# A change to a kernel

A Trainium2 kernel in Tile for eight cores. Each change is traced through the code before it is run; then its result is given, and at the end why.

## The inputs

From the reference program:

~~~python
kernel_name = 'mk_conv_preact_d2_conv_nchw512_ab1c07'
_drawn_inputs = setup_float32
def setup_float32(seed: int = 0):
    np.random.seed(seed)
    _w = jnp.asarray
    def _rec_inputs():
        import jax
        import jax.numpy as jnp
        _gk = jax.random.key(0)
        x = -0.0002928 + 1 * jax.random.normal(jax.random.fold_in(_gk, 1), (8, 512, 32, 32), jnp.float32)
        return x
    x = _rec_inputs()
    def _L0_conv_setup():
        import jax, jax.numpy as jnp
        import numpy as np
        DIM = 512
        NUM_HEADS = 8
        KEY_DIM = 64
        VALUE_DIM = 64
        key = jax.random.key(0)
        k1, k2, k3, k4, k5 = jax.random.split(key, 5)
        s = DIM ** (-0.5)
        x = jax.random.normal(k1, (8, DIM, 32, 32), dtype=jnp.float32)
        query_proj = jax.random.normal(k2, (NUM_HEADS, KEY_DIM, DIM), dtype=jnp.float32) * s
        key_proj = jax.random.normal(k3, (DIM, KEY_DIM), dtype=jnp.float32) * s
        value_proj = jax.random.normal(k4, (DIM, VALUE_DIM), dtype=jnp.float32) * s
        out_proj = jax.random.normal(k5, (DIM, NUM_HEADS, VALUE_DIM), dtype=jnp.float32) * s
        return {'x': x, 'query_proj': query_proj, 'key_proj': key_proj, 'value_proj': value_proj, 'out_proj': out_proj}
    _L0_conv_all = _L0_conv_setup()
    _L0_conv_in = {k: v for k, v in _L0_conv_all.items() if k in ('query_proj', 'key_proj', 'value_proj', 'out_proj', )}
    del _L0_conv_all
    def _L1_conv_setup():
        import jax, jax.numpy as jnp
        import numpy as np
        key = jax.random.key(0)
        k1, k2, k3, k4, k5 = jax.random.split(key, 5)
        B, Cin, H, W = (64, 512, 28, 28)
        Cout, Rout, Rin, KH, KW = (512, 128, 128, 3, 3)
        scale = 0.05
        return {'x': jax.random.normal(k1, (B, Cin, H, W), dtype=jnp.float32), 'first_factor': jax.random.normal(k2, (Rin, Cin), dtype=jnp.float32) * scale, 'core_tensor': jax.random.normal(k3, (Rout, Rin, KH, KW), dtype=jnp.float32) * scale, 'last_factor': jax.random.normal(k4, (Cout, Rout), dtype=jnp.float32) * scale, 'bias': jax.random.normal(k5, (Cout,), dtype=jnp.float32) * scale}
    _L1_conv_all = _L1_conv_setup()
    _L1_conv_in = {k: v for k, v in _L1_conv_all.items() if k in ('first_factor', 'core_tensor', 'last_factor', 'bias', )}
    del _L1_conv_all
    return {
        "x": x,
        "L0_conv_query_proj": _L0_conv_in["query_proj"],
        "L0_conv_key_proj": _L0_conv_in["key_proj"],
        "L0_conv_value_proj": _L0_conv_in["value_proj"],
        "L0_conv_out_proj": _L0_conv_in["out_proj"],
        "L1_conv_first_factor": _L1_conv_in["first_factor"],
        "L1_conv_core_tensor": _L1_conv_in["core_tensor"],
        "L1_conv_last_factor": _L1_conv_in["last_factor"],
        "L1_conv_bias": _L1_conv_in["bias"],
    }
def setup_float32(seed=0):
    import zlib
    import numpy as np
    out = dict(_drawn_inputs(seed))
    spreads = {}
    factors = {}
    for name, (base, spread) in spreads.items():
        noise = np.random.default_rng([zlib.crc32(name.encode()), seed]).standard_normal(out[name].shape)
        drawn = base * np.exp(spread * noise) if base else spread * noise
        out[name] = jnp.asarray(drawn.astype(out[name].dtype))
    for name, factor in factors.items():
        out[name] = (out[name] * factor).astype(out[name].dtype)
    return out
def setup_inputs():
    return {k: jnp.asarray(v).astype(jnp.bfloat16) for k, v in setup_float32(0).items()}
~~~

## The kernel

This version passes the check below.

~~~python
import numpy as np
import ml_dtypes
import concourse.bass as bass
import concourse.tile as tile
from concourse import mybir
from concourse.libnrt import (
    PhysicalAddress,
    get_dma_mask_from_physical,
    logical_to_physical_core_id,
)
F32 = mybir.dt.float32
BF16 = mybir.dt.bfloat16
ACT = mybir.ActivationFunctionType
ALU = mybir.AluOpType
def input_shard_spec():
    return {"x": (("core_a", "core_b", "hbm"), None, None, None)}
def kernel(tc: tile.TileContext, ins: dict, outs: list) -> None:
    nc = tc.nc
    out = outs[0]
    x = ins["x"][0].rearrange("(t p) h w -> p t (h w)", p=128)
    wq = ins["L0_conv_query_proj"].rearrange("h k d -> (h k) d").rearrange("(c p) d -> p c d", p=128)
    wk = ins["L0_conv_key_proj"].rearrange("(t p) k -> p t k", p=128)
    wv = ins["L0_conv_value_proj"].rearrange("(t p) k -> p t k", p=128)
    wo = ins["L0_conv_out_proj"].rearrange("d h v -> d (h v)").rearrange("(t p) e -> p t e", p=128)
    ff = ins["L1_conv_first_factor"]
    core = ins["L1_conv_core_tensor"].rearrange("p q a b -> p q (a b)")
    lf = ins["L1_conv_last_factor"].rearrange("(t p) r -> p t r", p=128)
    bias = ins["L1_conv_bias"].rearrange("(t p) -> p t", p=128)
    ident_np = np.eye(128, dtype=np.float32).astype(ml_dtypes.bfloat16)
    group_np = np.kron(np.eye(8), np.full((16, 16), 1.0 / 16)).astype(np.float32)
    ident_d = nc.inline_tensor(ident_np, name="ident_c")
    group_d = nc.inline_tensor(group_np, name="group_c")
    with (
        tc.tile_pool(name="const", bufs=1) as cp,
        tc.tile_pool(name="pp", bufs=3) as pp,
        tc.tile_pool(name="small", bufs=4) as sp,
        tc.tile_pool(name="psS", bufs=2, space=bass.MemoryType.PSUM) as psS,
        tc.tile_pool(name="psO", bufs=1, space=bass.MemoryType.PSUM) as psO,
        tc.tile_pool(name="psM", bufs=2, space=bass.MemoryType.PSUM) as psM,
    ):
        fixed = tc.manual_schedule(engines={mybir.EngineType.PE})
        fixed.__enter__()
        nc.scalar.preload_act_table_set("natural_log_exp_and_others")
        res = cp.tile([128, 8, 4, 1024], BF16, name="res")
        collective = tc.collective(replica_groups=[list(range(8))], shared_outs=[res[:]], sems=4)
        cc_ = collective.__enter__()
        x_sb = cp.tile([128, 4, 1024], BF16, name="x_sb")
        for t in range(4):
            nc.sync.dma_start(out=x_sb[:, t, :], in_=x[:, t, :])
        ident = cp.tile([128, 128], BF16, name="ident")
        nc.scalar.dma_start(out=ident[:], in_=ident_d[:, :])
        group = cp.tile([128, 128], F32, name="group")
        nc.scalar.dma_start(out=group[:], in_=group_d[:, :])
        wq_n = cp.tile([128, 4, 512], BF16, name="wq_n")
        nc.scalar.dma_start(out=wq_n[:], in_=wq)
        wkk = cp.tile([128, 4, 128], BF16, name="wkk")
        nc.scalar.dma_start(out=wkk[:, :, 0:64], in_=wk)
        nc.scalar.dma_start(out=wkk[:, :, 64:128], in_=wk)
        wv_n = cp.tile([128, 4, 64], BF16, name="wv_n")
        nc.scalar.dma_start(out=wv_n[:], in_=wv)
        wo_n = cp.tile([128, 4, 512], BF16, name="wo_n")
        nc.sync.dma_start(out=wo_n[:], in_=wo)
        ff_n = cp.tile([128, 512], BF16, name="ff_n")
        nc.sync.dma_start(out=ff_n[:], in_=ff[:, :])
        core_n = cp.tile([128, 128, 9], BF16, name="core_n")
        nc.sync.dma_start(out=core_n[:], in_=core)
        lf_n = cp.tile([128, 4, 128], BF16, name="lf_n")
        nc.sync.dma_start(out=lf_n[:], in_=lf)
        bias_b = cp.tile([128, 4], BF16, name="bias_b")
        with nc.allow_non_contiguous_dma(reason="512 bias words"):
            nc.sync.dma_start(out=bias_b[:], in_=bias)
        bias_sb = cp.tile([128, 4], F32, name="bias_sb")
        nc.vector.tensor_copy(out=bias_sb[:], in_=bias_b[:])
        eps = cp.tile([128, 1], F32, name="eps")
        nc.vector.memset(eps[:], 1e-5)
        rpad = cp.tile([128, 34, 34], BF16, name="rpad")
        nc.gpsimd.memset(rpad[:], 0.0)
        v_sb = cp.tile([128, 8, 65], BF16, name="v_sb")
        nc.gpsimd.memset(v_sb[:], 1.0)
        shift = cp.tile([128, 1], F32, name="shift")
        nc.vector.memset(shift[:], 0.0)
        def group_norm_coeffs(stats, k, name):
            ps = psM.tile([128, k, 2], F32, name="ps_" + name, tag="m")
            nc.tensor.matmul(ps[:], lhsT=group[:], rhs=stats, start=True, stop=True)
            g = sp.tile([128, k, 2], F32, name="g_" + name)
            nc.vector.tensor_copy(out=g[:], in_=ps[:])
            var = sp.tile([128, k], F32, name="var_" + name)
            nc.vector.tensor_tensor(out=var[:], in0=g[:, :, 0], in1=g[:, :, 0], op=ALU.mult)
            nc.vector.tensor_tensor(out=var[:], in0=g[:, :, 1], in1=var[:], op=ALU.subtract)
            scale = sp.tile([128, k], F32, name="scale_" + name)
            nc.scalar.activation(out=scale[:], in_=var[:], func=ACT.Ln, bias=eps[:])
            nc.scalar.activation(out=scale[:], in_=scale[:], func=ACT.Exp, scale=-0.5)
            nbias = sp.tile([128, k], F32, name="nbias_" + name)
            nc.vector.scalar_tensor_tensor(
                out=nbias[:], in0=g[:, :, 0], scalar=-1.0, in1=scale[:], op0=ALU.mult, op1=ALU.mult
            )
            return scale, nbias
        def channel_stats(stats, t, src_halves, name):
            bn = sp.tile([128, 2, 6], F32, name="bn_" + name)
            for j in range(2):
                nc.vector.bn_stats(out=bn[:, j, :], in_=src_halves[j])
            mv = sp.tile([128, 2], F32, name="mv_" + name)
            nc.vector.bn_aggr(out=mv[:], in_=bn[:])
            nc.vector.tensor_copy(out=stats[:, t, 0:1], in_=mv[:, 0:1])
            nc.vector.scalar_tensor_tensor(
                out=stats[:, t, 1:2], in0=mv[:, 0:1], scalar=mv[:, 0:1], in1=mv[:, 1:2],
                op0=ALU.mult, op1=ALU.add,
            )
        wqT = cp.tile([128, 4, 512], BF16, name="wqT")
        for t in range(4):
            pt = psM.tile([128, 512], BF16, name="pt", tag="m")
            for c in range(4):
                nc.tensor.transpose(pt[:, c * 128:(c + 1) * 128], wq_n[:, c, t * 128:(t + 1) * 128], ident[:])
            nc.scalar.copy(out=wqT[:, t, :], in_=pt[:])
        stats1 = cp.tile([128, 4, 2], F32, name="stats1")
        for t in range(4):
            channel_stats(stats1, t, [x_sb[:, t, 0:512], x_sb[:, t, 512:1024]], "a")
        scale1, nbias1 = group_norm_coeffs(stats1[:], 4, "a")
        xn = cp.tile([128, 4, 1024], BF16, name="xn")
        for t in range(4):
            nc.vector.tensor_scalar(
                out=xn[:, t, :], in0=x_sb[:, t, :], scalar1=scale1[:, t:t + 1], scalar2=nbias1[:, t:t + 1],
                op0=ALU.mult, op1=ALU.add,
            )
        kk = cp.tile([128, 1024], BF16, name="kk")
        for j in range(2):
            pk = psM.tile([128, 512], F32, name="pk", tag="m")
            for t in range(4):
                nc.tensor.matmul(pk[:], lhsT=wkk[:, t, :], rhs=xn[:, t, j * 512:(j + 1) * 512], start=t == 0, stop=t == 3)
            nc.vector.tensor_copy(out=kk[:, j * 512:(j + 1) * 512], in_=pk[:])
        q_sb = cp.tile([128, 4, 1024], BF16, name="q_sb")
        def project_q(c, j):
            pq = psM.tile([128, 512], F32, name="pq", tag="m")
            for t in range(4):
                nc.tensor.matmul(
                    pq[:], lhsT=wqT[:, t, c * 128:(c + 1) * 128], rhs=xn[:, t, j * 512:(j + 1) * 512],
                    start=t == 0, stop=t == 3,
                )
            nc.vector.tensor_copy(out=q_sb[:, c, j * 512:(j + 1) * 512], in_=pq[:])
        project_q(0, 0)
        project_q(1, 0)
        pv = psM.tile([128, 8, 64], F32, name="pv", tag="m")
        for m in range(8):
            for t in range(4):
                nc.tensor.matmul(
                    pv[:, m, :], lhsT=xn[:, t, m * 128:(m + 1) * 128], rhs=wv_n[:, t, :], start=t == 0, stop=t == 3
                )
        nc.vector.tensor_copy(out=v_sb[:, :, 0:64], in_=pv[:])
        woT = cp.tile([128, 4, 512], BF16, name="woT")
        ffT = cp.tile([128, 4, 128], BF16, name="ffT")
        lfT = cp.tile([128, 4, 128], BF16, name="lfT")
        coreT = cp.tile([128, 9, 128], BF16, name="coreT")
        def transposed_weights(which):
            if which < 4:
                c = which
                pt = psM.tile([128, 512], BF16, name="ptw", tag="m")
                for t in range(4):
                    nc.tensor.transpose(pt[:, t * 128:(t + 1) * 128], wo_n[:, t, c * 128:(c + 1) * 128], ident[:])
                nc.vector.tensor_copy(out=woT[:, c, :], in_=pt[:])
            elif which == 4:
                pt = psM.tile([128, 512], BF16, name="ptf", tag="m")
                for t in range(4):
                    nc.tensor.transpose(pt[:, t * 128:(t + 1) * 128], ff_n[:, t * 128:(t + 1) * 128], ident[:])
                nc.vector.tensor_copy(out=ffT[:].rearrange("p t r -> p (t r)"), in_=pt[:])
            elif which == 5:
                pt = psM.tile([128, 512], BF16, name="ptl", tag="m")
                for t in range(4):
                    nc.tensor.transpose(pt[:, t * 128:(t + 1) * 128], lf_n[:, t, :], ident[:])
                nc.vector.tensor_copy(out=lfT[:].rearrange("p t r -> p (t r)"), in_=pt[:])
            else:
                first = (which - 6) * 3
                pt = psM.tile([128, 384], BF16, name="ptc", tag="m")
                for i in range(3):
                    nc.tensor.transpose(pt[:, i * 128:(i + 1) * 128], core_n[:, :, first + i], ident[:])
                nc.vector.tensor_copy(
                    out=coreT[:, first:first + 3, :].rearrange("p a q -> p (a q)"), in_=pt[:]
                )
        x1 = cp.tile([128, 4, 1024], BF16, name="x1")
        xn2 = cp.tile([128, 4, 1024], BF16, name="xn2")
        stats2 = cp.tile([128, 4, 2], F32, name="stats2")
        rpart = cp.tile([128, 1024], F32, name="rpart")
        steps = [(u, g, m) for u in range(4) for g in range(2) for m in range(8)]
        scores = {}
        later = {}
        def emit_scores(s):
            u, g, m = s
            ps = psS.tile([128, 2, 512], F32, name="ps")
            for cc in range(2):
                for e in range(2):
                    nc.tensor.matmul(
                        ps[:, e, cc * 256:(cc + 1) * 256],
                        lhsT=kk[e * 64:(e + 1) * 64, m * 128:(m + 1) * 128],
                        rhs=q_sb[e * 64:(e + 1) * 64, 2 * g + cc, u * 256:(u + 1) * 256], start=True, stop=True,
                    )
            scores[s] = ps
        def at_step(n, fn, *args):
            later.setdefault(min(n, len(steps)), []).append((fn, args))
        def run_later(n):
            for fn, args in later.pop(n, []):
                fn(*args)
        def transpose_o(o_sb, oT, g):
            pt = psM.tile([128, 512], BF16, name="pto", tag="m")
            for cc in range(2):
                for i in range(2):
                    nc.tensor.transpose(
                        pt[:, (cc * 2 + i) * 128:(cc * 2 + i + 1) * 128], o_sb[:, cc * 2 + i, :, :].rearrange("p e v -> p (e v)"), ident[:]
                    )
            nc.vector.tensor_copy(out=oT[:, 2 * g:2 * g + 2, :].rearrange("p c n -> p (c n)"), in_=pt[:])
        def project_out(oT, u, par):
            px = psM.tile([128, 512], F32, name="px", tag="m")
            for c in range(4):
                nc.tensor.matmul(px[:], lhsT=oT[:, c, par::2], rhs=woT[:, c, :], start=c == 0, stop=c == 3)
            cols = slice(par * 512, (par + 1) * 512)
            nc.vector.tensor_tensor(out=x1[:, u, cols], in0=px[:], in1=x_sb[:, u, cols], op=ALU.add)
        def norm2(u):
            channel_stats(stats2, u, [x1[:, u, 0:512], x1[:, u, 512:1024]], "b")
            scale2, nbias2 = group_norm_coeffs(stats2[:, u:u + 1, :], 1, "b")
            nc.vector.tensor_scalar(
                out=xn2[:, u, :], in0=x1[:, u, :], scalar1=scale2[:, 0:1], scalar2=nbias2[:, 0:1],
                op0=ALU.mult, op1=ALU.add,
            )
        def partial_r(j):
            pr = psM.tile([128, 512], F32, name="prp", tag="m")
            for t in range(3):
                nc.tensor.matmul(pr[:], lhsT=ffT[:, t, :], rhs=xn2[:, t, j * 512:(j + 1) * 512], start=t == 0, stop=t == 2)
            nc.vector.tensor_copy(out=rpart[:, j * 512:(j + 1) * 512], in_=pr[:])
        weights = list(range(9))
        at_step(0, project_q, 2, 0)
        at_step(1, project_q, 3, 0)
        for c in range(4):
            at_step(18 + 2 * c, project_q, c, 1)
        for w in range(9):
            at_step(3 + w + (w > 4), transposed_weights, w)
        at_step(60, partial_r, 0)
        at_step(62, partial_r, 1)
        oT = po = None
        emit_scores(steps[0])
        for n, s in enumerate(steps):
            u, g, m = s
            if m == 0:
                if g == 0:
                    oT = pp.tile([128, 4, 256], BF16, name="oT", bufs=2)
                po = psO.tile([128, 2, 512], F32, name="po")
            p = pp.tile([128, 2, 512], BF16, name="p")
            nc.scalar.activation(out=p[:], in_=scores.pop(s)[:], func=ACT.Exp, bias=shift[:])
            if n + 1 < len(steps):
                emit_scores(steps[n + 1])
            run_later(n)
            for e in range(2):
                for i in range(4):
                    nc.tensor.matmul(
                        po[:, e, i * 65:(i + 1) * 65], lhsT=p[:, e, i * 128:(i + 1) * 128], rhs=v_sb[:, m, :],
                        start=m == 0 and i == 0, stop=m == 7 and i == 3, skip_group_check=True,
                    )
            if m == 7:
                po4 = po[:, :, 0:260].rearrange("p e (i v) -> p e i v", v=65)
                rec = sp.tile([128, 2, 4], F32, name="rec")
                nc.vector.reciprocal(out=rec[:], in_=po4[:, :, :, 64])
                o_sb = pp.tile([128, 4, 2, 64], BF16, name="o_sb", bufs=2)
                nc.vector.tensor_tensor(
                    out=o_sb[:].rearrange("p i e v -> p e i v"), in0=po4[:, :, :, 0:64],
                    in1=rec[:].unsqueeze(3).to_broadcast([128, 2, 4, 64]), op=ALU.mult,
                )
                at_step(n + 2, transpose_o, o_sb, oT, g)
                if g == 1:
                    at_step(n + 4, project_out, oT, u, 0)
                    at_step(n + 5, project_out, oT, u, 1)
                    at_step(n + 8, norm2, u)
        for n in sorted(later):
            run_later(n)
        for j in range(2):
            pr = psM.tile([128, 512], F32, name="pr", tag="m")
            nc.tensor.matmul(pr[:], lhsT=ffT[:, 3, :], rhs=xn2[:, 3, j * 512:(j + 1) * 512], start=True, stop=True)
            nc.vector.tensor_tensor(
                out=rpad[:, 1 + 16 * j:17 + 16 * j, 1:33], in0=pr[:].rearrange("p (a b) -> p a b", b=32),
                in1=rpart[:, j * 512:(j + 1) * 512].rearrange("p (a b) -> p a b", b=32), op=ALU.add,
            )
        y_sb = cp.tile([128, 1024], BF16, name="y_sb")
        for j in range(2):
            py = psM.tile([128, 512], F32, name="py", tag="m")
            for a in range(9):
                dy, dx = a // 3, a % 3
                nc.tensor.matmul(
                    py[:], lhsT=coreT[:, a, :], rhs=rpad[:, 16 * j + dy:16 * j + dy + 16, dx:dx + 32],
                    start=a == 0, stop=a == 8,
                )
            nc.scalar.copy(out=y_sb[:, j * 512:(j + 1) * 512], in_=py[:])
        mine = [cp.tile([128, 1024], BF16, name=f"mine{d}") for d in range(4)]
        for d in range(4):
            for j in range(2):
                pz = psM.tile([128, 512], F32, name="pz", tag="m")
                nc.tensor.matmul(
                    pz[:], lhsT=lfT[:, d, :], rhs=y_sb[:, j * 512:(j + 1) * 512], start=True, stop=True
                )
                nc.vector.scalar_tensor_tensor(
                    out=mine[d][:, j * 512:(j + 1) * 512], in0=pz[:], scalar=bias_sb[:, d:d + 1],
                    in1=x1[:, d, j * 512:(j + 1) * 512], op0=ALU.add, op1=ALU.add,
                )
        fixed.__exit__(None, None, None)
        for d in range(4):
            for arm in tc.SwitchCoreId([mybir.EngineType.Pool, mybir.EngineType.SP, mybir.EngineType.Activation], n=256):
                rank = arm.logical % 8
                base = arm.logical - rank
                phys0 = logical_to_physical_core_id(base, arm.node_id_4)
                if rank == 0:
                    if d == 0:
                        cc_.wait_entry_barrier(synchronizes=[res[:]])
                    total = 0
                    for r in range(1, 8):
                        src = logical_to_physical_core_id(base + r, arm.node_id_4)
                        total += bin(get_dma_mask_from_physical(src, phys0)).count("1")
                    nc.sync.dma_start(
                        out=out[0, d * 128:(d + 1) * 128].rearrange("p h w -> p (h w)"), in_=mine[d][:]
                    )
                    cc_.wait_inc(cc_.sems[d], total, acquire=[res[:, :, d, :]])
                    for r in range(1, 8):
                        eng = nc.sync if r % 2 else nc.scalar
                        eng.dma_start(
                            out=out[r, d * 128:(d + 1) * 128].rearrange("p h w -> p (h w)"),
                            in_=res[:, r, d, :],
                        )
                else:
                    pa = PhysicalAddress.from_phys(phys0)
                    cc_.remote_dma(
                        res[:, rank, d, :], mine[d][:], remote_sem=cc_.sems[d], pid=pa.pnc, routing_id=pa.rid,
                        dma_engine_mask=get_dma_mask_from_physical(arm.pa.phys, phys0),
                    )
        collective.__exit__(None, None, None)
~~~

## The check

Each version is built for the chip and then run in the instruction-level simulator with its race detector on. The run must end, and the outputs must be finite and agree with the reference within bounds. A version can fail by a data race, a semaphore race, a deadlock, NaN or inf, wrong values, a read of memory that it has not written, or a refusal by the build. The simulator fills memory that was never written with NaN and refuses most reads of bytes that still belong to an earlier tile. Tile gives a tile its slot at its first write; tiles of one tag take their slots in the order in which the code first writes them, while other ready work may be reordered; a deadlock over slots is found when the kernel is built.

## Change 1, to the kernel above

~~~diff
--- before.py
+++ after.py
@@ -45,56 +45,41 @@
         collective = tc.collective(replica_groups=[list(range(8))], shared_outs=[res[:]], sems=4)
         cc_ = collective.__enter__()
         x_sb = cp.tile([128, 4, 1024], BF16, name="x_sb")
-        for t in range(4):
+        for t in (0, 2):
             nc.sync.dma_start(out=x_sb[:, t, :], in_=x[:, t, :])
+            nc.scalar.dma_start(out=x_sb[:, t + 1, :], in_=x[:, t + 1, :])
+        wq_n = cp.tile([128, 4, 512], BF16, name="wq_n")
+        nc.sync.dma_start(out=wq_n[:], in_=wq)
         ident = cp.tile([128, 128], BF16, name="ident")
-        nc.scalar.dma_start(out=ident[:], in_=ident_d[:, :])
+        nc.gpsimd.dma_start(out=ident[:], in_=ident_d[:, :])
         group = cp.tile([128, 128], F32, name="group")
-        nc.scalar.dma_start(out=group[:], in_=group_d[:, :])
-        wq_n = cp.tile([128, 4, 512], BF16, name="wq_n")
-        nc.scalar.dma_start(out=wq_n[:], in_=wq)
+        nc.gpsimd.dma_start(out=group[:], in_=group_d[:, :])
         wkk = cp.tile([128, 4, 128], BF16, name="wkk")
-        nc.scalar.dma_start(out=wkk[:, :, 0:64], in_=wk)
-        nc.scalar.dma_start(out=wkk[:, :, 64:128], in_=wk)
+        nc.sync.dma_start(out=wkk[:, :, 0:64], in_=wk)
         wv_n = cp.tile([128, 4, 64], BF16, name="wv_n")
-        nc.scalar.dma_start(out=wv_n[:], in_=wv)
+        nc.sync.dma_start(out=wv_n[:], in_=wv)
         wo_n = cp.tile([128, 4, 512], BF16, name="wo_n")
         nc.sync.dma_start(out=wo_n[:], in_=wo)
         ff_n = cp.tile([128, 512], BF16, name="ff_n")
         nc.sync.dma_start(out=ff_n[:], in_=ff[:, :])
+        lf_n = cp.tile([128, 4, 128], BF16, name="lf_n")
+        nc.sync.dma_start(out=lf_n[:], in_=lf)
         core_n = cp.tile([128, 128, 9], BF16, name="core_n")
         nc.sync.dma_start(out=core_n[:], in_=core)
-        lf_n = cp.tile([128, 4, 128], BF16, name="lf_n")
-        nc.sync.dma_start(out=lf_n[:], in_=lf)
         bias_b = cp.tile([128, 4], BF16, name="bias_b")
         with nc.allow_non_contiguous_dma(reason="512 bias words"):
             nc.sync.dma_start(out=bias_b[:], in_=bias)
-        bias_sb = cp.tile([128, 4], F32, name="bias_sb")
-        nc.vector.tensor_copy(out=bias_sb[:], in_=bias_b[:])
         eps = cp.tile([128, 1], F32, name="eps")
         nc.vector.memset(eps[:], 1e-5)
+        shift = cp.tile([128, 1], F32, name="shift")
+        nc.vector.memset(shift[:], 0.0)
+        v_sb = cp.tile([128, 8, 65], BF16, name="v_sb")
+        nc.gpsimd.memset(v_sb[:, :, 64:65], 1.0)
         rpad = cp.tile([128, 34, 34], BF16, name="rpad")
         nc.gpsimd.memset(rpad[:], 0.0)
-        v_sb = cp.tile([128, 8, 65], BF16, name="v_sb")
-        nc.gpsimd.memset(v_sb[:], 1.0)
-        shift = cp.tile([128, 1], F32, name="shift")
-        nc.vector.memset(shift[:], 0.0)
-        def group_norm_coeffs(stats, k, name):
-            ps = psM.tile([128, k, 2], F32, name="ps_" + name, tag="m")
-            nc.tensor.matmul(ps[:], lhsT=group[:], rhs=stats, start=True, stop=True)
-            g = sp.tile([128, k, 2], F32, name="g_" + name)
-            nc.vector.tensor_copy(out=g[:], in_=ps[:])
-            var = sp.tile([128, k], F32, name="var_" + name)
-            nc.vector.tensor_tensor(out=var[:], in0=g[:, :, 0], in1=g[:, :, 0], op=ALU.mult)
-            nc.vector.tensor_tensor(out=var[:], in0=g[:, :, 1], in1=var[:], op=ALU.subtract)
-            scale = sp.tile([128, k], F32, name="scale_" + name)
-            nc.scalar.activation(out=scale[:], in_=var[:], func=ACT.Ln, bias=eps[:])
-            nc.scalar.activation(out=scale[:], in_=scale[:], func=ACT.Exp, scale=-0.5)
-            nbias = sp.tile([128, k], F32, name="nbias_" + name)
-            nc.vector.scalar_tensor_tensor(
-                out=nbias[:], in0=g[:, :, 0], scalar=-1.0, in1=scale[:], op0=ALU.mult, op1=ALU.mult
-            )
-            return scale, nbias
+        nc.gpsimd.tensor_copy(out=wkk[:, :, 64:128], in_=wkk[:, :, 0:64])
+        bias_sb = cp.tile([128, 4], F32, name="bias_sb")
+        nc.gpsimd.tensor_copy(out=bias_sb[:], in_=bias_b[:])
         def channel_stats(stats, t, src_halves, name):
             bn = sp.tile([128, 2, 6], F32, name="bn_" + name)
             for j in range(2):
@@ -106,82 +91,130 @@
                 out=stats[:, t, 1:2], in0=mv[:, 0:1], scalar=mv[:, 0:1], in1=mv[:, 1:2],
                 op0=ALU.mult, op1=ALU.add,
             )
+        def channel_stats_act(stats, t, src, name):
+            junk = pp.tile([128, 1024], BF16, name="junk_" + name, bufs=1)
+            nc.scalar.activation(
+                out=junk[:], in_=src, func=ACT.Square, scale=1.0 / 32.0, accum_out=stats[:, t, 1:2]
+            )
+            junk2 = pp.tile([128, 1024], BF16, name="junk2_" + name, bufs=1)
+            nc.scalar.activation(
+                out=junk2[:], in_=src, func=ACT.Copy, scale=1.0 / 1024.0, accum_out=stats[:, t, 0:1]
+            )
+        def group_norm_coeffs(stats, k, name):
+            ps = psM.tile([128, k, 2], F32, name="ps_" + name, tag="m")
+            nc.tensor.matmul(ps[:], lhsT=group[:], rhs=stats, start=True, stop=True)
+            mean = sp.tile([128, k], F32, name="mean_" + name)
+            nc.vector.tensor_copy(out=mean[:], in_=ps[:, :, 0])
+            var = sp.tile([128, k], F32, name="var_" + name)
+            nc.vector.tensor_tensor(out=var[:], in0=mean[:], in1=mean[:], op=ALU.mult)
+            nc.vector.tensor_tensor(out=var[:], in0=ps[:, :, 1], in1=var[:], op=ALU.subtract)
+            scale = sp.tile([128, k], F32, name="scale_" + name)
+            nc.scalar.activation(out=scale[:], in_=var[:], func=ACT.Ln, bias=eps[:])
+            nc.scalar.activation(out=scale[:], in_=scale[:], func=ACT.Exp, scale=-0.5)
+            return mean, scale
+        stats1 = cp.tile([128, 4, 2], F32, name="stats1")
+        channel_stats(stats1, 0, [x_sb[:, 0, 0:512], x_sb[:, 0, 512:1024]], "a")
+        channel_stats_act(stats1, 1, x_sb[:, 1, :], "a")
+        for t in (2, 3):
+            channel_stats(stats1, t, [x_sb[:, t, 0:512], x_sb[:, t, 512:1024]], "a")
         wqT = cp.tile([128, 4, 512], BF16, name="wqT")
+        pq16 = psS.tile([128, 4, 512], BF16, name="ps")
         for t in range(4):
-            pt = psM.tile([128, 512], BF16, name="pt", tag="m")
             for c in range(4):
-                nc.tensor.transpose(pt[:, c * 128:(c + 1) * 128], wq_n[:, c, t * 128:(t + 1) * 128], ident[:])
-            nc.scalar.copy(out=wqT[:, t, :], in_=pt[:])
-        stats1 = cp.tile([128, 4, 2], F32, name="stats1")
-        for t in range(4):
-            channel_stats(stats1, t, [x_sb[:, t, 0:512], x_sb[:, t, 512:1024]], "a")
-        scale1, nbias1 = group_norm_coeffs(stats1[:], 4, "a")
+                nc.tensor.transpose(pq16[:, t, c * 128:(c + 1) * 128], wq_n[:, c, t * 128:(t + 1) * 128], ident[:])
+        nc.scalar.copy(out=wqT[:, 0:2, :], in_=pq16[:, 0:2, :])
+        nc.scalar.copy(out=wqT[:, 2:4, :], in_=pq16[:, 2:4, :])
+        mean1, scale1 = group_norm_coeffs(stats1[:], 4, "a")
+        nbias1 = sp.tile([128, 4], F32, name="nbias1")
+        nc.vector.scalar_tensor_tensor(
+            out=nbias1[:], in0=mean1[:], scalar=-1.0, in1=scale1[:], op0=ALU.mult, op1=ALU.mult
+        )
+        woT = cp.tile([128, 4, 512], BF16, name="woT")
+        ffT = cp.tile([128, 4, 128], BF16, name="ffT")
+        lfT = cp.tile([128, 4, 128], BF16, name="lfT")
+        coreT = cp.tile([128, 9, 128], BF16, name="coreT")
+        po16 = psS.tile([128, 4, 512], BF16, name="ps")
+        for c in range(4):
+            for t in range(4):
+                nc.tensor.transpose(po16[:, c, t * 128:(t + 1) * 128], wo_n[:, t, c * 128:(c + 1) * 128], ident[:])
+        nc.scalar.copy(out=woT[:], in_=po16[:])
         xn = cp.tile([128, 4, 1024], BF16, name="xn")
         for t in range(4):
             nc.vector.tensor_scalar(
-                out=xn[:, t, :], in0=x_sb[:, t, :], scalar1=scale1[:, t:t + 1], scalar2=nbias1[:, t:t + 1],
-                op0=ALU.mult, op1=ALU.add,
+                out=xn[:, t, 0:512], in0=x_sb[:, t, 0:512], scalar1=mean1[:, t:t + 1], scalar2=scale1[:, t:t + 1],
+                op0=ALU.subtract, op1=ALU.mult,
+            )
+        for t in range(4):
+            nc.vector.tensor_scalar(
+                out=xn[:, t, 512:1024], in0=x_sb[:, t, 512:1024], scalar1=mean1[:, t:t + 1],
+                scalar2=scale1[:, t:t + 1], op0=ALU.subtract, op1=ALU.mult,
             )
         kk = cp.tile([128, 1024], BF16, name="kk")
-        for j in range(2):
+        q_sb = cp.tile([128, 4, 1024], BF16, name="q_sb")
+        def project_k(j):
             pk = psM.tile([128, 512], F32, name="pk", tag="m")
             for t in range(4):
                 nc.tensor.matmul(pk[:], lhsT=wkk[:, t, :], rhs=xn[:, t, j * 512:(j + 1) * 512], start=t == 0, stop=t == 3)
+                if t < 3:
+                    yield
             nc.vector.tensor_copy(out=kk[:, j * 512:(j + 1) * 512], in_=pk[:])
-        q_sb = cp.tile([128, 4, 1024], BF16, name="q_sb")
+        def project_q_pair(g, u):
+            pq = psM.tile([128, 2, 256], F32, name="pq", tag="m")
+            for i in range(2):
+                for t in range(4):
+                    c = 2 * g + i
+                    nc.tensor.matmul(
+                        pq[:, i, :], lhsT=wqT[:, t, c * 128:(c + 1) * 128], rhs=xn[:, t, u * 256:(u + 1) * 256],
+                        start=t == 0, stop=t == 3,
+                    )
+                    if t % 2 == 1 and (i, t) != (1, 3):
+                        yield
+            nc.vector.tensor_copy(out=q_sb[:, 2 * g:2 * g + 2, u * 256:(u + 1) * 256], in_=pq[:])
         def project_q(c, j):
-            pq = psM.tile([128, 512], F32, name="pq", tag="m")
+            pq = psM.tile([128, 512], F32, name="pqj", tag="m")
             for t in range(4):
                 nc.tensor.matmul(
                     pq[:], lhsT=wqT[:, t, c * 128:(c + 1) * 128], rhs=xn[:, t, j * 512:(j + 1) * 512],
                     start=t == 0, stop=t == 3,
                 )
+                if t < 3:
+                    yield
             nc.vector.tensor_copy(out=q_sb[:, c, j * 512:(j + 1) * 512], in_=pq[:])
-        project_q(0, 0)
-        project_q(1, 0)
-        pv = psM.tile([128, 8, 64], F32, name="pv", tag="m")
-        for m in range(8):
-            for t in range(4):
-                nc.tensor.matmul(
-                    pv[:, m, :], lhsT=xn[:, t, m * 128:(m + 1) * 128], rhs=wv_n[:, t, :], start=t == 0, stop=t == 3
-                )
-        nc.vector.tensor_copy(out=v_sb[:, :, 0:64], in_=pv[:])
-        woT = cp.tile([128, 4, 512], BF16, name="woT")
-        ffT = cp.tile([128, 4, 128], BF16, name="ffT")
-        lfT = cp.tile([128, 4, 128], BF16, name="lfT")
-        coreT = cp.tile([128, 9, 128], BF16, name="coreT")
-        def transposed_weights(which):
-            if which < 4:
-                c = which
-                pt = psM.tile([128, 512], BF16, name="ptw", tag="m")
+        def project_v(half):
+            pv = psM.tile([128, 4, 64], F32, name="pv", tag="m")
+            for i in range(4):
+                m = half * 4 + i
                 for t in range(4):
-                    nc.tensor.transpose(pt[:, t * 128:(t + 1) * 128], wo_n[:, t, c * 128:(c + 1) * 128], ident[:])
-                nc.vector.tensor_copy(out=woT[:, c, :], in_=pt[:])
-            elif which == 4:
-                pt = psM.tile([128, 512], BF16, name="ptf", tag="m")
+                    nc.tensor.matmul(
+                        pv[:, i, :], lhsT=xn[:, t, m * 128:(m + 1) * 128], rhs=wv_n[:, t, :],
+                        start=t == 0, stop=t == 3,
+                    )
+                if i < 3:
+                    yield
+            nc.vector.tensor_copy(out=v_sb[:, half * 4:half * 4 + 4, 0:64], in_=pv[:])
+        def run(gen):
+            for _ in gen:
+                pass
+        def conv_weights(part):
+            if part == 0:
+                pt = psO.tile([128, 9, 128], BF16, name="po")
+                for i in range(9):
+                    nc.tensor.transpose(pt[:, i, :], core_n[:, :, i], ident[:])
+                nc.vector.tensor_copy(out=coreT[:], in_=pt[:])
+            else:
+                src, dst = (ff_n, ffT) if part == 1 else (lf_n, lfT)
+                pt = psM.tile([128, 4, 128], BF16, name="ptw", tag="m")
                 for t in range(4):
-                    nc.tensor.transpose(pt[:, t * 128:(t + 1) * 128], ff_n[:, t * 128:(t + 1) * 128], ident[:])
-                nc.vector.tensor_copy(out=ffT[:].rearrange("p t r -> p (t r)"), in_=pt[:])
-            elif which == 5:
-                pt = psM.tile([128, 512], BF16, name="ptl", tag="m")
-                for t in range(4):
-                    nc.tensor.transpose(pt[:, t * 128:(t + 1) * 128], lf_n[:, t, :], ident[:])
-                nc.vector.tensor_copy(out=lfT[:].rearrange("p t r -> p (t r)"), in_=pt[:])
-            else:
-                first = (which - 6) * 3
-                pt = psM.tile([128, 384], BF16, name="ptc", tag="m")
-                for i in range(3):
-                    nc.tensor.transpose(pt[:, i * 128:(i + 1) * 128], core_n[:, :, first + i], ident[:])
-                nc.vector.tensor_copy(
-                    out=coreT[:, first:first + 3, :].rearrange("p a q -> p (a q)"), in_=pt[:]
-                )
+                    sl = src[:, t * 128:(t + 1) * 128] if part == 1 else src[:, t, :]
+                    nc.tensor.transpose(pt[:, t, :], sl, ident[:])
+                nc.vector.tensor_copy(out=dst[:], in_=pt[:])
+            yield
         x1 = cp.tile([128, 4, 1024], BF16, name="x1")
         xn2 = cp.tile([128, 4, 1024], BF16, name="xn2")
         stats2 = cp.tile([128, 4, 2], F32, name="stats2")
         rpart = cp.tile([128, 1024], F32, name="rpart")
         steps = [(u, g, m) for u in range(4) for g in range(2) for m in range(8)]
         scores = {}
-        later = {}
         def emit_scores(s):
             u, g, m = s
             ps = psS.tile([128, 2, 512], F32, name="ps")
@@ -193,48 +226,73 @@
                         rhs=q_sb[e * 64:(e + 1) * 64, 2 * g + cc, u * 256:(u + 1) * 256], start=True, stop=True,
                     )
             scores[s] = ps
-        def at_step(n, fn, *args):
-            later.setdefault(min(n, len(steps)), []).append((fn, args))
-        def run_later(n):
-            for fn, args in later.pop(n, []):
-                fn(*args)
         def transpose_o(o_sb, oT, g):
             pt = psM.tile([128, 512], BF16, name="pto", tag="m")
             for cc in range(2):
                 for i in range(2):
                     nc.tensor.transpose(
-                        pt[:, (cc * 2 + i) * 128:(cc * 2 + i + 1) * 128], o_sb[:, cc * 2 + i, :, :].rearrange("p e v -> p (e v)"), ident[:]
+                        pt[:, (cc * 2 + i) * 128:(cc * 2 + i + 1) * 128],
+                        o_sb[:, cc * 2 + i, :, :].rearrange("p e v -> p (e v)"), ident[:]
                     )
             nc.vector.tensor_copy(out=oT[:, 2 * g:2 * g + 2, :].rearrange("p c n -> p (c n)"), in_=pt[:])
+            yield
         def project_out(oT, u, par):
             px = psM.tile([128, 512], F32, name="px", tag="m")
             for c in range(4):
                 nc.tensor.matmul(px[:], lhsT=oT[:, c, par::2], rhs=woT[:, c, :], start=c == 0, stop=c == 3)
+                if c < 3:
+                    yield
             cols = slice(par * 512, (par + 1) * 512)
             nc.vector.tensor_tensor(out=x1[:, u, cols], in0=px[:], in1=x_sb[:, u, cols], op=ALU.add)
         def norm2(u):
             channel_stats(stats2, u, [x1[:, u, 0:512], x1[:, u, 512:1024]], "b")
-            scale2, nbias2 = group_norm_coeffs(stats2[:, u:u + 1, :], 1, "b")
+            mean2, scale2 = group_norm_coeffs(stats2[:, u:u + 1, :], 1, "b")
             nc.vector.tensor_scalar(
-                out=xn2[:, u, :], in0=x1[:, u, :], scalar1=scale2[:, 0:1], scalar2=nbias2[:, 0:1],
-                op0=ALU.mult, op1=ALU.add,
-            )
+                out=xn2[:, u, :], in0=x1[:, u, :], scalar1=mean2[:, 0:1], scalar2=scale2[:, 0:1],
+                op0=ALU.subtract, op1=ALU.mult,
+            )
+            yield
         def partial_r(j):
             pr = psM.tile([128, 512], F32, name="prp", tag="m")
             for t in range(3):
                 nc.tensor.matmul(pr[:], lhsT=ffT[:, t, :], rhs=xn2[:, t, j * 512:(j + 1) * 512], start=t == 0, stop=t == 2)
+                if t < 2:
+                    yield
             nc.vector.tensor_copy(out=rpart[:, j * 512:(j + 1) * 512], in_=pr[:])
-        weights = list(range(9))
-        at_step(0, project_q, 2, 0)
-        at_step(1, project_q, 3, 0)
+        queue = []
+        def add_extra(gen, ready, deadline):
+            queue.append([False, ready, deadline, gen])
+        def run_extras(n, budget):
+            while queue:
+                due = any(item[2] <= n for item in queue)
+                if budget <= 0 and not due:
+                    return
+                open_items = [item for item in queue if item[0]]
+                if not open_items:
+                    open_items = [item for item in queue if item[1] <= n]
+                if not open_items:
+                    return
+                item = min(open_items, key=lambda it: it[2])
+                item[0] = True
+                budget -= 1
+                if next(item[3], "end") == "end":
+                    queue.remove(item)
+        run(project_k(0))
+        run(project_q_pair(0, 0))
+        emit_scores(steps[0])
+        emit_scores(steps[1])
+        run(project_v(0))
+        run(project_k(1))
+        add_extra(project_v(1), 0, 2)
+        add_extra(project_q_pair(1, 0), 0, 5)
+        add_extra(conv_weights(1), 1, 17)
+        add_extra(conv_weights(2), 1, 18)
+        add_extra(project_q_pair(0, 1), 0, 13)
+        add_extra(project_q_pair(1, 1), 0, 21)
         for c in range(4):
-            at_step(18 + 2 * c, project_q, c, 1)
-        for w in range(9):
-            at_step(3 + w + (w > 4), transposed_weights, w)
-        at_step(60, partial_r, 0)
-        at_step(62, partial_r, 1)
+            add_extra(project_q(c, 1), 0, 29 if c < 2 else 37)
+        run(conv_weights(0))
         oT = po = None
-        emit_scores(steps[0])
         for n, s in enumerate(steps):
             u, g, m = s
             if m == 0:
@@ -243,9 +301,8 @@
                 po = psO.tile([128, 2, 512], F32, name="po")
             p = pp.tile([128, 2, 512], BF16, name="p")
             nc.scalar.activation(out=p[:], in_=scores.pop(s)[:], func=ACT.Exp, bias=shift[:])
-            if n + 1 < len(steps):
-                emit_scores(steps[n + 1])
-            run_later(n)
+            if n + 2 < len(steps):
+                emit_scores(steps[n + 2])
             for e in range(2):
                 for i in range(4):
                     nc.tensor.matmul(
@@ -261,13 +318,17 @@
                     out=o_sb[:].rearrange("p i e v -> p e i v"), in0=po4[:, :, :, 0:64],
                     in1=rec[:].unsqueeze(3).to_broadcast([128, 2, 4, 64]), op=ALU.mult,
                 )
-                at_step(n + 2, transpose_o, o_sb, oT, g)
+                add_extra(transpose_o(o_sb, oT, g), n + 2, n + 5)
                 if g == 1:
-                    at_step(n + 4, project_out, oT, u, 0)
-                    at_step(n + 5, project_out, oT, u, 1)
-                    at_step(n + 8, norm2, u)
-        for n in sorted(later):
-            run_later(n)
+                    add_extra(project_out(oT, u, 0), n + 3, n + 12)
+                    add_extra(project_out(oT, u, 1), n + 4, n + 13)
+                    add_extra(norm2(u), n + 5, n + 15)
+                    if u == 2:
+                        add_extra(partial_r(0), n + 12, n + 100)
+                        add_extra(partial_r(1), n + 12, n + 101)
+            run_extras(n, 1)
+        run_extras(1000, 1000)
+        assert not queue
         for j in range(2):
             pr = psM.tile([128, 512], F32, name="pr", tag="m")
             nc.tensor.matmul(pr[:], lhsT=ffT[:, 3, :], rhs=xn2[:, 3, j * 512:(j + 1) * 512], start=True, stop=True)
~~~

### Trace

1. Hunks in order.
 - Loads: `x_sb` split over sync and scalar; `ident`, `group` moved to gpsimd; `wkk[:, :, 64:128]` becomes a gpsimd copy; `bias_sb` is cast on gpsimd; the `v_sb` memset shrinks to column 64.
 - Statistics: new `channel_stats_act` for t=1; `group_norm_coeffs` returns `mean, scale`.
 - Weights: `pq16` and `po16` in psS, `conv_weights(0)` in psO, parts 1 and 2 in psM tag "m".
 - `xn` is written in halves with subtract and mult. Projections become generators.
 - Scores run two steps ahead. `at_step` gives way to `queue` and `run_extras`.

2. Loads. Does every byte have a writer? `for t in (0, 2)` loads t and t+1, so planes 0 to 3. `wkk[:, :, 0:64]` comes by DMA and `nc.gpsimd.tensor_copy(out=wkk[:, :, 64:128], in_=wkk[:, :, 0:64])` fills the rest, SBUF to SBUF, so the GpSimd ban on PSUM is not touched. `bias_sb` reads `bias_b`, also SBUF. The copy follows its DMA by a dependency on the same tile, not by queue order. Covered.

3. `v_sb`: column 64 is set by `memset(v_sb[:, :, 64:65], 1.0)`; columns 0:64 of m=0..3 come from `run(project_v(0))`, and m=4..7 only from the queued `project_v(1)`. Whether that is traced before step 4 reads m=4 is settled in step 7.

4. Statistics for t=1. Square with scale 1/32 sums (x/32)² = x²/1024 over 1024 elements: E[x²] goes to `stats[:, t, 1:2]`. Copy with scale 1/1024 sums to the mean in `0:1`. That matches what `channel_stats` writes: the mean, and mean² + variance. The Trainium skill's activation-table page says the accumulator adds the fp32 results, so the bf16 `junk` output costs no accuracy, and `stats1` is F32. Whether `accum_out` replaces the old contents is not printed; its ordinary meaning is a fresh sum. A small residual risk stays here.

5. `group_norm_coeffs`: `in0=ps[:, :, 1]` with `in1=var[:]` is one PSUM tensor input, which VectorE allows. var = E[x²] − mean²; scale = exp(−0.5 ln(var+eps)). The new `tensor_scalar` gives (x − mean)·scale, equal to the old x·scale − mean·scale. `norm2` uses the same form with k=1. `nbias1` is written and never read, which harms nothing.

6. PSUM. psS holds two slots of [128,2,512] F32, 4096 B each, four banks; `pq16` and `po16` are [128,4,512] BF16, also 4096 B, under name "ps". psO: [128,9,128] BF16 is 2304 B inside the 4096 B slot under "po". psM has two banks. The total is 8 of 8 if the given name serves as the tag; were the Python variable's name used, `pq16` would ask for banks that do not exist. The explicit `name="ps"` and `name="po"` indicate the former. Transposes are 256 B each: in `coreT`'s tile i=7 ends at 2048 and i=8 starts in the next bank, so none straddles. All slots here are written whole or only read where written, as `pt[:]` covers exactly 9×128.

7. The queue, by hand. `project_v(1)` takes four `next` calls: n=0 one, n=1 one, n=2 is due (`item[2] <= n`), so the third and fourth run there. Its copy is traced at the end of step 2; step 4 reads m=4. `project_q_pair(1, 0)`, deadline 5: n=3, n=4, the remaining two at n=5. `emit_scores(steps[8])`, the first with g=1, runs at n=6. Step 3's question closes here too.

8. Later q columns. `project_q_pair(0, 1)` writes 256:512 for c=0,1: n=6 to 9; step 16 is emitted at n=14. `transpose_o` from n=7 runs at n=10 and 11. `conv_weights(1)` takes 12 and 13, `conv_weights(2)` 14 and 15. `project_q_pair(1, 1)` takes 16 to 19; step 24 is emitted at n=22. At n=20 the (0,1) transpose is due and completes. `project_out(oT,0,0)` takes 21 to 24, parity 1 takes 25 to 28, then the due (1,0) transpose also completes at 28. At n=29 both `project_q(0, 1)` and `project_q(1, 1)` are due and finish; step 32 is emitted at n=30. `project_q(2,1)` takes 31 to 34; `project_q(3,1)` is forced at n=37; step 40 is emitted at n=38. Every column of `q_sb` precedes its reader.

9. Order inside each u: deadlines 5, 12, 13, 15 after the g=1 step keep transpose, the two projections, then `norm2`. For u=2 (n=47): transpose 49–50, projections 51–58, the next g=0 transpose 59–60, `norm2(2)` 61–62. `partial_r(0)` opens at n=63 and reads `xn2` planes 0..2, all written; `ffT` was written at n=12. In `run_extras(1000, 1000)` all items are due: `partial_r(0)` ends, then the last transpose (68), projections (75, 76), `norm2(3)` (78), `partial_r(1)`. The queue empties, so `assert not queue` holds.

10. Slots. Could an open generator holding a psM slot block another? `open_items` is preferred, so only one is open at once, and its slot is freed by a copy that needs only earlier PE work. psS: score tiles 0 and 1 wait for the ACT copies of `pq16` and `po16`, whose transposes precede them in the fixed PE order. In the loop `emit_scores(steps[n + 2])` reuses the slot freed by Exp n, which needs scores n, already issued. `conv_weights(0)` releases "po" through its `coreT` copy before the first AV matmul. `oT` and `o_sb` with two buffers: the third `o_sb` is at n=23, its predecessor read at n=10; the fourth at n=31, read at n=20; `oT` of u=2 follows the last u=0 read at n=28. No cycle.

11. Accumulation. In `pq` the group i=0 finishes before i=1 starts in that bank, and `pv` runs its four groups in turn; a later start clears bits, not data, and no earlier group resumes. Between yields the other PE work goes to other banks. In psO the first AV matmul of each e, with start, clears its own one of the two banks that the transposes used. kk: steps 0 and 1 need columns 0:256 from `project_k(0)`; m=4 is emitted at n=2, after `run(project_k(1))`.

12. `woT` is filled before the loop from `po16` with the index order `[:, c, t*128]` as formerly; `lfT` and `coreT` keep their layouts. The remote sends and semaphores are untouched, and the new gpsimd DMAs write tiles that Tile tracks. SBUF grows by about 4 KiB of junk, far from the limit.

13. Weighing: no fault followed to failure. The riskiest new access is AV matmul m=4 on `v_sb`, closed by `add_extra(project_v(1), 0, 2)` with the due rule. Residual doubts are the builder's tag by name and `accum_out`. The forecast is a pass.

Verdict before the run: it passes the check (chance of passing: 88 in 100).

### Result

The version passed the check.

## Why change 1 passed

A near version deadlocked:

~~~text
concourse.bass_interp.DeadlockException: Deadlock detected!
Tile o_sb_754 (needed by I-755, InstTensorTensor from kernel.py::311) is waiting for a slot of tag 'o_sb' (without tag= or offset=, a tile's tag is its name) of pool 'pp' (bufs=2); all of that tag's slots are held by o_sb_469, o_sb_613.
Tile po_757 (needed by I-765, InstMatmult from kernel.py::302) is waiting for a slot of tag 'po' (without tag= or offset=, a tile's tag is its name) of pool 'psO' (bufs=1); all of that tag's slots are held by po_618.
If the tiles on a line above must be live at the same time, raise bufs= for their tag or give some of them another tag.
[cut]
~~~

From that version to this one (the hunks that bear on the fault; one other is left out):

~~~diff
--- before.py
+++ after.py
@@ -261,15 +261,21 @@
             nc.vector.tensor_copy(out=rpart[:, j * 512:(j + 1) * 512], in_=pr[:])
         queue = []
-        def add_extra(gen, ready=0, deadline=None):
-            queue.append([ready, deadline, gen])
+        def add_extra(gen, ready, deadline):
+            queue.append([False, ready, deadline, gen])
         def run_extras(n, budget):
             while queue:
-                ready, deadline, gen = queue[0]
-                due = any(d is not None and d <= n for _, d, _ in queue)
-                if not due and (budget <= 0 or ready > n):
+                due = any(item[2] <= n for item in queue)
+                if budget <= 0 and not due:
                     return
+                open_items = [item for item in queue if item[0]]
+                if not open_items:
+                    open_items = [item for item in queue if item[1] <= n]
+                if not open_items:
+                    return
+                item = min(open_items, key=lambda it: it[2])
+                item[0] = True
                 budget -= 1
-                if next(gen, "end") == "end":
-                    queue.pop(0)
+                if next(item[3], "end") == "end":
+                    queue.remove(item)
         run(project_k(0))
         run(project_q_pair(0, 0))
@@ -313,12 +319,12 @@
                     in1=rec[:].unsqueeze(3).to_broadcast([128, 2, 4, 64]), op=ALU.mult,
                 )
-                add_extra(transpose_o(o_sb, oT, g), n + 2)
+                add_extra(transpose_o(o_sb, oT, g), n + 2, n + 5)
                 if g == 1:
-                    add_extra(project_out(oT, u, 0), n + 3)
-                    add_extra(project_out(oT, u, 1), n + 4)
-                    add_extra(norm2(u), n + 8)
+                    add_extra(project_out(oT, u, 0), n + 3, n + 12)
+                    add_extra(project_out(oT, u, 1), n + 4, n + 13)
+                    add_extra(norm2(u), n + 5, n + 15)
                     if u == 2:
-                        add_extra(partial_r(0), n + 12)
-                        add_extra(partial_r(1), n + 13)
+                        add_extra(partial_r(0), n + 12, n + 100)
+                        add_extra(partial_r(1), n + 12, n + 101)
             run_extras(n, 1)
         run_extras(1000, 1000)
~~~

The easiest place to break is the pair of `o_sb` slots (`bufs=2`). The third `o_sb`, written at n=23, needs the first one's slot, and that frees only after `transpose_o` has read it on PE, whose order is fixed.

Here `transpose_o(o_sb, oT, g), n + 2, n + 5` has deadline 12, and `min(open_items, key=lambda it: it[2])` picks it once the open generator ends. It is called at n=10 and 11. The later reuses also hold: the second `o_sb` is read at n=20 and its slot is needed at n=31.

The near version took `queue[0]` and gave the transpose no deadline. Recounted, with the `project_q` lines outside the printed hunks as they stand here, the first transpose is reached at n=34, behind the projections and weights.

The third `o_sb` then waits at n=23. The message names it: `o_sb_754`, with both slots held. Its multiply reads `po_618`, so `po_757` gets no slot and the first AV matmul of n=24 stalls. The transpose that would free a slot stands behind that matmul on PE; that last link is likely, since the message is cut.

The rule, a slot granted at first write and a fixed PE order, comes from the check's text, the code and the message. The starting kernel was protected by `at_step(n + 2, transpose_o, o_sb, oT, g)`.

The trace in hindsight.

Steps 7 to 10 decided it. The recount agrees: four calls for each projection, transposes at n=10–11, 20, 28 and 59–60, `partial_r(0)` opening at n=63. Step 10 took up the very `o_sb` reuse on which the near version deadlocked.

Two doubts were left open. The tag by name in step 6 is settled by the message: "without tag= or offset=, a tile's tag is its name". For `accum_out` in step 4, which rested on its "ordinary meaning", the pass shows that the simulator's values suit the check; a chip run was not made.

To carry over. When fixed-order PE work is moved into a budgeted queue, count for each slot of a small pool the step at which its last PE reader is actually issued. That step must come before PE work that depends on the slot's next tile.
